# A change to a kernel

A Trainium2 kernel in raw Bass. Each change is traced through the code before it is run; then its result is given, and at the end why.

## The inputs

From the reference program:

~~~python
kernel_name = 'mk_macaron_d1_jaxref_r8_63a2c7'
_drawn_inputs = setup_inputs
def setup_inputs(seed: int=0):
    np.random.seed(seed)
    _w = jnp.asarray
    def _L0_attn_setup():
        import jax, jax.numpy as jnp
        import numpy as np
        HEADS = 16
        DIM_HEAD = 64
        key = jax.random.key(seed)
        ks = jax.random.split(key, 5)
        b, n, dim = (4, 256, 128)
        return {'x': jax.random.normal(ks[0], (b, n, dim), dtype=jnp.float32), 'Wq': jax.random.normal(ks[1], (dim, HEADS * DIM_HEAD), dtype=jnp.float32) * dim ** (-0.5), 'Wkv': jax.random.normal(ks[2], (dim, DIM_HEAD), dtype=jnp.float32) * dim ** (-0.5), 'null_kv': jax.random.normal(ks[3], (DIM_HEAD,), dtype=jnp.float32), 'Wout': jax.random.normal(ks[4], (HEADS * DIM_HEAD, dim), dtype=jnp.float32) * (HEADS * DIM_HEAD) ** (-0.5)}
    _L0_attn_in = _L0_attn_setup()
    def _L0_ffn_setup():
        import jax, jax.numpy as jnp
        import numpy as np
        N_HEADS = 16
        NUM_EXPERTS = 4
        TOP_K = 2
        D_MODEL = 128
        GATE_HID = 128
        key = jax.random.key(seed)
        ks = jax.random.split(key, 12)
        B, T, C, E = (2, 128, D_MODEL, NUM_EXPERTS)
        s = 1.0 / np.sqrt(C)
        return {'hidden_states': jax.random.normal(ks[0], (B, T, C), jnp.float32), 'Wq': jax.random.normal(ks[1], (E, C, C), jnp.float32) * s, 'bq': jnp.zeros((E, C), jnp.float32), 'Wk': jax.random.normal(ks[2], (E, C, C), jnp.float32) * s, 'bk': jnp.zeros((E, C), jnp.float32), 'Wv': jax.random.normal(ks[3], (E, C, C), jnp.float32) * s, 'bv': jnp.zeros((E, C), jnp.float32), 'Wg1': jax.random.normal(ks[4], (C, GATE_HID), jnp.float32) * s, 'bg1': jnp.zeros((GATE_HID,), jnp.float32), 'Wg2': jax.random.normal(ks[5], (GATE_HID, E), jnp.float32) / np.sqrt(GATE_HID), 'bg2': jnp.zeros((E,), jnp.float32), 'Wo': jax.random.normal(ks[6], (C, C), jnp.float32) * s, 'bo': jnp.zeros((C,), jnp.float32)}
    _L0_ffn_in = _L0_ffn_setup()
    _d = {'L0_attn_x': _L0_attn_in['x'], 'L0_attn_Wq': _L0_attn_in['Wq'], 'L0_attn_Wkv': _L0_attn_in['Wkv'], 'L0_attn_null_kv': _L0_attn_in['null_kv'], 'L0_attn_Wout': _L0_attn_in['Wout'], 'L0_ffn_Wq': _L0_ffn_in['Wq'], 'L0_ffn_bq': _L0_ffn_in['bq'], 'L0_ffn_Wk': _L0_ffn_in['Wk'], 'L0_ffn_bk': _L0_ffn_in['bk'], 'L0_ffn_Wv': _L0_ffn_in['Wv'], 'L0_ffn_bv': _L0_ffn_in['bv'], 'L0_ffn_Wg1': _L0_ffn_in['Wg1'], 'L0_ffn_bg1': _L0_ffn_in['bg1'], 'L0_ffn_Wg2': _L0_ffn_in['Wg2'], 'L0_ffn_bg2': _L0_ffn_in['bg2'], 'L0_ffn_Wo': _L0_ffn_in['Wo'], 'L0_ffn_bo': _L0_ffn_in['bo']}
    _x0 = _d['L0_attn_x']
    _d['L0_attn_x'] = jax.random.normal(jax.random.fold_in(jax.random.key(seed), 1), (2, 1024, 128), dtype=_x0.dtype)
    del _x0
    return _d
def setup_inputs(seed=0):
    import zlib
    import numpy as np
    out = dict(_drawn_inputs(seed))
    spreads = {'L0_ffn_bq': (0.0, 0.8),
     'L0_ffn_bk': (0.0, 2.0),
     'L0_ffn_bv': (0.0, 0.1),
     'L0_ffn_bg1': (0.0, 2.0),
     'L0_ffn_bg2': (0.0, 0.8),
     'L0_ffn_bo': (0.0, 0.1)}
    factors = {'L0_ffn_Wg1': 8.0}
    for name, (base, spread) in spreads.items():
        noise = np.random.default_rng([zlib.crc32(name.encode()), seed]).standard_normal(out[name].shape)
        drawn = base * np.exp(spread * noise) if base else spread * noise
        out[name] = jnp.asarray(drawn.astype(out[name].dtype))
    for name, factor in factors.items():
        out[name] = (out[name] * factor).astype(out[name].dtype)
    return out
~~~

## The kernel

This version passes the check below. Parts that the changes do not touch are left out, as marked.

~~~python
from contextlib import ExitStack
import concourse.bass as bass
from concourse import mybir
F32 = mybir.dt.float32
BF16 = mybir.dt.bfloat16
ALU = mybir.AluOpType
ACT = mybir.ActivationFunctionType
AX = mybir.AxisListType.X
P = 128
C = 128
EPS = 1e-5
def build(nc, x_in, a_wq, a_wkv, a_null, a_wout, f_wq, f_bq, f_wk, f_bk, f_wv, f_bv,
          f_wg1, f_bg1, f_wg2, f_bg2, f_wo, f_bo, out):
    B, T, _ = x_in.shape
    NT = T // P
    HALF = 512
    E = f_wq.shape[0]
    FH = 16
    FD = C // FH
    F_SCALE = float(FD) ** -0.5
    UNITS = B * FH
    NB = 4
    SHIFT = 7
    AH, AD = 16, a_wkv.shape[1]
    PAIRS = AH // 2
    A_SCALE = float(AD) ** -0.5
    KEYS = T + 1
# ... lines 28 to 30 left out
    with ExitStack() as ctx:
        def sb(name, shape, dt=F32):
            return ctx.enter_context(nc.sbuf_tensor(name, shape, dt))
        def sem(name):
            return ctx.enter_context(nc.semaphore(name))
        q_parts_dram = nc.dram_tensor("q_parts_dram", [UNITS, 3, FD, T], BF16)
        k_parts_dram = nc.dram_tensor("k_parts_dram", [UNITS, 3, FD, T], BF16)
        o_dram = nc.dram_tensor("o_dram", [UNITS, FD, 2, 4, HALF], F32)
        x = sb("x", [P, B * NT, C])
        xn = sb("xn", [P, NT, C])
        xnT = sb("xnT", [P, B, T])
# ... lines 42 to 45 left out
        eps_col = sb("eps_col", [P, 1])
        w_experts = sb("w_experts", [P, E, 4, C])
        w_mix = sb("w_mix", [P, B, 4, C])
        b_experts = sb("b_experts", [P, 2, E])
        b_mix = sb("b_mix", [P, B, 2])
        wg1 = sb("wg1", [P, C])
        wg2 = sb("wg2", [P, E])
        bg1 = sb("bg1", [P, 1])
# ... lines 54 to 59 stand in the diff
        lg = sb("lg", [P, E])
        g_cmp = sb("g_cmp", [P, E, E])
        g_eq = sb("g_eq", [P, E, E])
        g_s = sb("g_s", [P, 8, E])
        gate = sb("gate", [P, B, E])
        neg_max = sb("neg_max", [P, NB, NT])
        max_parts = sb("max_parts", [P, 32], BF16)
        max_T = sb("max_T", [P, 32], BF16)
        wkv2 = sb("wkv2", [P, 2, AD])
        wout = sb("wout", [P, PAIRS, C])
        null_col = sb("null_col", [P, 1])
        null_sel = sb("null_sel", [P, PAIRS * AH])
        null_out = sb("null_out", [AH, C])
        ident_bf = sb("ident_bf", [P, P], BF16)
        causal = sb("causal", [P, P], BF16)
        wq_pair = sb("wq_pair", [P, 2, 2 * AD])
        a_neg_max = sb("a_neg_max", [P, 2 * NT])
        a_sum = sb("a_sum", [P, 2 * NT])
# ... lines 78 to 84 stand in the diff
            n = 1
            for k in shape:
                n *= k
            words = n if dt == F32 else (n + 1) // 2
            flat = arena[:, at[0]:at[0] + words]
            at[0] += words
            assert at[0] <= ARENA, at[0]
            if dt != F32:
                flat = flat.bitcast(dt)[:, 0:n]
            if len(shape) == 1:
                return flat
            names = "abcdef"[:len(shape)]
            return flat.rearrange(f"p ({' '.join(names)}) -> p {' '.join(names)}", **dict(zip(names, shape)))
        k_a = carve([B, KEYS + 1], BF16)
        k_b = carve([B, KEYS + 1], BF16)
        av = carve([B, NT, AD])
        q_part = carve([3, T], BF16)
        q_rest = carve([T])
        Q_S_AT = at[0]
        q_s = carve([2, 2, 3, T], BF16)
        a_probs = carve([RING, KEYS + 3])
        PROBS_T_AT = at[0]
        probs_T = [carve([2, 4 * (qh + 1), HALF]) for qh in range(2)]
        o_T = carve([PAIRS, T])
        at[0] = PROBS_T_AT
        kvf = carve([KEYS + 1])
        kvr = carve([KEYS + 1])
        at[0] = 0
        qkf = carve([2, T])
        qkr = carve([2, T])
        at[0] = Q_S_AT
        q_stack = carve([NB, T], BF16)
        k_stack = carve([NB, T], BF16)
        v_unit = carve([NB, NT, 32])
# ... lines 119 to 124 stand in the diff
        probs = carve([2 * NT, HALF])
        o_all = carve([B, 2, 2, T])
        num = carve([B, T])
        den = carve([B, T])
        ps = ctx.enter_context(nc.psum_tensor("ps", [P, 8, HALF], F32))
        EXP_BANK = [0, 1, 2] * 5 + [1]
        MAX_BANK = [3, 5]
        PV_BANK = 7
        S_BANK = [3, 0]
        GATE_BANK = [6, 1]
        T_BANK = [5, 6]
        w_loaded = sem("w_loaded")
        aw_loaded = sem("aw_loaded")
        wq_loaded = [sem(f"wq_loaded_{k}") for k in range(2)]
        act_waited = sem("act_waited")
        kv_done = sem("kv_done")
        av_done = sem("av_done")
        av_ready = sem("av_ready")
        kvf_ready = sem("kvf_ready")
        kvr_ready = sem("kvr_ready")
# ... lines 145 to 171 left out
        dve_link = sem("dve_link")
# ... lines 173 to 198 left out
        max_read = sem("max_read")
        max_T_ready = sem("max_T_ready")
        max_link = sem("max_link")
        max_rows = sem("max_rows")
        scores_done = sem("scores_done")
        probs_ready = sem("probs_ready")
        pv_done = sem("pv_done")
# ... lines 206 to 211 stand in the diff
        y_done = sem("y_done")
        x_ready = sem("x_ready")
        out_stored = sem("out_stored")
        N_W = 14
        STEPS = [(qh, hh, 4 * qh + k) for qh in range(2) for hh in range(2) for k in range(4)]
        NS = len(STEPS)
        USES = [[(k, min(4, qt + 1 - k)) for k in range(0, qt + 1, 4)] for _, _, qt in STEPS]
        FIRST_USE = [sum(len(USES[s]) for s in range(t)) for t in range(NS)]
        V0_STEPS = (0, 1)
        Q_STEPS = (3, 6)
        V1_STEPS = (8, 9, 10, 11)
        P0_STEPS = (12, 13)
        Y_STEPS = (13, 14)
        def q_uses(pg, first, h):
# ... lines 226 to 231 stand in the diff
        def _(sp):
            for b in range(B):
                sp.dma_start(x[:, b * NT:(b + 1) * NT, :], x_in[b].rearrange("(t p) c -> p t c", p=P)).then_inc(x_loaded[b], 16)
            for k, w in enumerate((f_wq, f_wk, f_wv)):
                sp.dma_start(w_experts[:, :, k, :], w.rearrange("e c d -> c e d")).then_inc(w_loaded, 16)
            sp.dma_start(w_experts[:, :, 3, :], f_bv.unsqueeze(0).broadcast_to([P, E, C])).then_inc(w_loaded, 16)
            with nc.allow_non_contiguous_dma(reason="biases onto partitions"):
                sp.dma_start(b_experts[:, 0, :], f_bq.rearrange("e c -> c e")).then_inc(w_loaded, 16)
                sp.dma_start(b_experts[:, 1, :], f_bk.rearrange("e c -> c e")).then_inc(w_loaded, 16)
            sp.dma_start(wg1[:, :], f_wg1).then_inc(w_loaded, 16)
            sp.dma_start(wg2[:, :], f_wg2).then_inc(w_loaded, 16)
# ... lines 243 to 248 stand in the diff
                sp.dma_start(null_col[h * AD:(h + 1) * AD, :], a_null.unsqueeze(1)).then_inc(aw_loaded, 16)
            sp.dma_start(wout[:, :, :], a_wout.rearrange("(p q) c -> q p c", q=P)).then_inc(aw_loaded, 16)
            sp.sem_inc(max_rows, 16)
            def store_parts(f, b):
                for i, part_ready in enumerate((part1_ready, part2_ready, part3_ready)):
                    sp.wait_ge(part_ready, 4 * f + 4)
                    for k, dram in enumerate((q_parts_dram, k_parts_dram)):
                        sp.dma_start(dram.ap()[b * FH:(b + 1) * FH, i],
                                     parts[:, k, i, :]).then_inc(parts_stored, 16)
            def load_stacks(g, u, ul, first):
# ... lines 259 to 261 left out
                sp.dma_start(q_stack[0:72, g, :],
                             q_parts_dram.ap()[bass.ds(ul, 1)].rearrange("u i d t -> u (i d) t").broadcast_to([3, 3 * FD, T])
                             ).then_inc(stacks_loaded[g], 16)
                for j in range(3):
                    sp.dma_start(k_stack[24 * j:24 * j + 24, g, :],
                                 k_parts_dram.ap()[bass.ds(ul, 1), j].broadcast_to([3, FD, T])).then_inc(stacks_loaded[g], 16)
            def store_o(g, u, ul):
                sp.wait_ge(o_ready, u + 1)
                for q in range(4):
                    sp.dma_start(o_dram.ap()[bass.ds(ul, 1), :, :, q, :].rearrange("u d k c -> (u d k) c"),
                                 o_unit[32 * q:32 * q + 2 * FD, g % 2, :]).then_inc(o_stored[g % 2], 16)
# ... lines 273 to 279 left out
            def ffn(ph):
                for b in range(B):
                    store_parts(ph * B + b, b)
                    sp.wait_ge(parts_stored, 96 * (B * ph + b + 1))
                    if b == 0:
                        sp.wait_ge(stacks_clear, 5 * ph + 4)
                        for g in range(NB):
                            load_stacks(g, ph * UNITS + g, g, ph == 0)
                max_rows_in(0, ph * UNITS)
                def load_o(b, u0, u1, stored):
                    for par in range(2):
                        sp.wait_ge(o_stored[par], 32 * UNITS * ph + 64 * ((stored + 1 - par) // 2))
                    sp.dma_start(o_all[(u0 - b * FH) * FD:(u1 - b * FH) * FD, b].rearrange("p k a t -> p (k a t)"),
                                 o_dram.ap()[u0:u1].rearrange("u d k q c -> (u d) (k q c)")).then_inc(o_loaded[b], 16)
                def body(ul, first, last):
                    for g in range(NB):
                        u = ph * UNITS + ul + g
                        if not (last and g == NB - 1):
                            max_rows_in((g + 1) % NB, u + 1)
                        if isinstance(ul, int) and ul == HB * NB and g == 0:
                            load_o(0, 0, FH, ul - 1)
                        if last and g == 1:
                            load_o(1, FH, UNITS - NB, ul)
                        if not (first and g == 0):
                            store_o((g - 1) % NB, u - 1, ul + g - 1)
                        if not last:
                            load_stacks(g, u + NB, ul + g + NB, False)
                body(0, True, False)
                with sp.Fori(1, HB) as i:
                    body(i * NB, False, False)
# ... lines 310 to 316 stand in the diff
                sp.dma_start(wq_pair[:, par, :], a_wq[:, bass.ds(pl * 2 * AD, 2 * AD)]).then_inc(wq_loaded[par], 16)
            def build_q_s(par, pg):
                sp.wait_ge(q3_ready, 2 * pg + 2)
                if not isinstance(pg, int) or pg >= 2:
                    sp.wait_ge(a_scores, NS * pg - NS)
                for hh in range(2):
                    rows = slice(hh * AD, (hh + 1) * AD)
                    sp.dma_start(q_s[AD:P, par, hh, :, :], q_part[rows, :, :]).then_inc(q_s_loaded[par], 16)
                    sp.dma_start(q_s[0:AD, par, hh, 0:2, :], q_part[rows, 0:2, :]).then_inc(q_s_loaded[par], 16)
                    sp.dma_start(q_s[0:AD, par, hh, 2, :], q_part[rows, 0, :]).then_inc(q_s_loaded[par], 16)
# ... lines 327 to 336 left out
                            nxt = pl + k + 2
                            load_wq(k, pg + 2, nxt % PAIRS if isinstance(nxt, int) else nxt)
                for b in range(B):
                    body(b, 0, False)
                    with sp.Fori(1, PAIRS // 2 - 1) as i:
                        body(b, i * 2, False)
                    body(b, PAIRS - 2, b == B - 1)
            ffn(0)
# ... lines 345 to 353 stand in the diff
            nc.gpsimd.memset(tri[:, :, :], 1.0).then_inc(const_ready, 1)
            pool.wait_ge(const_ready, 2)
            nc.gpsimd.affine_select(out=ident[:, :], in_=ident[:, :], compare_op=ALU.is_equal, fill=0.0, base=0,
                                    pattern=[[-1, P]], channel_multiplier=1).then_inc(const_ready, 1)
            nc.gpsimd.affine_select(out=tri[:, :, :], in_=tri[:, :, :], compare_op=ALU.is_ge, fill=0.0, base=-1,
                                    pattern=[[1, E], [-1, E]], channel_multiplier=0).then_inc(const_ready, 1)
            nc.gpsimd.memset(max_parts[:, :], 0.0).then_inc(const_ready, 1)
            pool.wait_ge(const_ready, 5)
# ... lines 362 to 371 left out
            def split(f):
                for c in range(4):
                    k, s = c // 2, slice((c % 2) * HALF, (c % 2 + 1) * HALF)
                    pool.wait_ge(part1_ready, 4 * f + c + 1)
                    nc.gpsimd.tensor_tensor(qkr[:, k, s], qkf[:, k, s], parts[:, k, 0, s], ALU.subtract).then_inc(rest_ready, 1)
                for c in range(4):
                    k, s = c // 2, slice((c % 2) * HALF, (c % 2 + 1) * HALF)
                    pool.wait_ge(part2_ready, 4 * f + c + 1)
                    nc.gpsimd.tensor_tensor(parts[:, k, 2, s], qkr[:, k, s], parts[:, k, 1, s], ALU.subtract).then_inc(part3_ready, 1)
            def prepare(g, u, ul, first):
# ... lines 382 to 386 left out
                nc.gpsimd.tensor_copy(v_unit[:, g, :, 0:2 * FD:2],
                                      v_all[:, bass.ds(ul, 1), :, :].rearrange("p u k d -> p (u k) d")).then_inc(v_unit_ready, 1)
                wait(v_unit_ready, u + 1)
            def clear_stacks(ph):
# ... lines 391 to 398 left out
                nc.gpsimd.memset(v_unit[:, :, :, 1:2 * FD:2], 1.0).then_inc(stacks_clear, 1)
                pool.wait_ge(stacks_clear, 5 * ph + 5)
            def ffn(ph):
                clear_stacks(ph)
                if ph == 0:
                    pool.wait_ge(aw_loaded, 16 * 5)
                    for h in range(2):
                        nc.gpsimd.tensor_copy(null_sel[h * AD:(h + 1) * AD, h:h + (PAIRS - 1) * (AH + 2) + 1:AH + 2],
                                              null_col[h * AD:(h + 1) * AD, :].broadcast_to([AD, PAIRS])).then_inc(const_ready, 1)
                        pool.wait_ge(const_ready, 10 + h)
                for b in range(B):
                    split(ph * B + b)
                    if b == 0:
                        pool.wait_ge(part3_ready, 4 * (ph * B + 1))
                        pool.wait_ge(v_ready, 2 * (ph * B + 1))
                        for g in range(NB - 1):
                            prepare(g, ph * UNITS + g, g, ph == 0)
                pool.wait_ge(part3_ready, 4 * B * (ph + 1))
                pool.wait_ge(v_ready, 2 * B * (ph + 1))
                def sums():
                    pool.wait_ge(o_loaded[0], 16 * (ph + 1))
                    for g in range(2):
                        s = slice(g * HALF, (g + 1) * HALF)
                        for kind, total in ((1, den), (0, num)):
                            nc.gpsimd.tensor_tensor(total[:, 0, s], o_all[:, 0, kind, 0, s], o_all[:, 0, kind, 1, s],
                                                    ALU.add).then_inc(den_ready, 1)
                    pool.wait_ge(den_ready, 4 * (ph + 1))
                def body(ul, last):
                    for g in range(NB):
                        if not last or g == 0:
                            prepare((g - 1) % NB, ph * UNITS + ul + g - 1 + NB, ul + g - 1 + NB, False)
# ... lines 430 to 434 left out
                for i in range(HB, UNITS // NB):
                    body(i * NB, i == UNITS // NB - 1)
                for g in range(2):
                    s = slice(g * HALF, (g + 1) * HALF)
                    pool.wait_ge(den_rec, 2 * ph + g + 1)
                    nc.gpsimd.tensor_tensor(num[:, 0, s], num[:, 0, s], den[:, 0, s], ALU.mult).then_inc(on_ready[0], 1)
            def q_third(pg, h):
                s = slice(h * HALF, (h + 1) * HALF)
# ... lines 443 to 445 left out
            def normalize(pg, t):
                n = 1 + (STEPS[t][2] + 1) * P
                wait(a_rsum_ready, NS * pg + t + 1)
                nc.gpsimd.tensor_scalar(a_probs[:, t % RING, 1:n], a_probs[:, t % RING, 1:n], a_rsum[:, t:t + 1], 1.0,
                                        ALU.mult, ALU.mult).then_inc(a_normed, 1)
# ... lines 451 to 467 left out
        def _(act):
            act.wait_ge(eps_ready, 1)
            act.sem_inc(probs_ready, TB)
            def norm_std(n, b):
                act.wait_ge(mv_ready, n + 1)
                nc.scalar.activation(rstd[:, b * NT:(b + 1) * NT], mean_var[:, b * NT:(b + 1) * NT, 1], ACT.Sqrt,
                                     bias=eps_col[:, 0:1]).then_inc(std_ready, 1)
            def norm_T(n, b, bank=0):
                for h in range(2):
                    act.wait_ge(xT_done, 2 * n + h + 1)
                    nc.scalar.activation(xnT[:, b, h * HALF:(h + 1) * HALF], ps[:, bank + h, :], ACT.Copy,
                                         accum_out=tok_sum[:, b, h:h + 1]).then_inc(xnT_ready, 1)
            def hidden(f):
                act.wait_ge(hid_done, f + 1)
                nc.scalar.activation(hid[:, :], ps[:, GATE_BANK[f % 2], 0:1].to_broadcast([P, P]), ACT.Relu, bias=bg1[:, 0:1],
                                     scale=1.0 / T).then_inc(hid_ready, 1)
# ... lines 484 to 486 left out
            def split(f):
                for c in range(4):
                    k, s = c // 2, slice((c % 2) * HALF, (c % 2 + 1) * HALF)
# ... lines 490 to 493 left out
                for c in range(4):
                    k, s = c // 2, slice((c % 2) * HALF, (c % 2 + 1) * HALF)
# ... lines 496 to 513 left out
            def q_first(pg, par, h):
                if h == 0 and (not isinstance(pg, int) or pg >= 1):
                    act.wait_ge(q_s_loaded[1 - par], 48 * (pg - 1 - (1 - par)) + 96)
                act.wait_ge(proj_done, 2 * pg + h + 1)
                nc.scalar.activation(q_part[:, 0, h * HALF:(h + 1) * HALF], ps[:, PV_BANK, :], ACT.Copy,
                                     scale=A_SCALE).then_inc(q1_ready, 1)
            def q_second(pg, h, k):
                act.wait_ge(pv_bank_free, k + 1)
                nc.scalar.activation(q_part[:, 1, h * HALF:(h + 1) * HALF], q_rest[:, h * HALF:(h + 1) * HALF],
                                     ACT.Copy).then_inc(q2_ready, 1)
            def a_exps(pg, t):
# ... lines 525 to 531 left out
                nc.scalar.activation(a_probs[:, t % RING, 0:n],
                                     ps[:, S_BANK[t % 2]:S_BANK[t % 2] + (n + HALF - 1) // HALF, :].rearrange("p a b -> p (a b)")[:, 0:n],
                                     ACT.Exp, bias=a_neg_max[:, t:t + 1], accum_out=a_sum[:, t:t + 1]).then_inc(a_exp, 1)
# ... lines 535 to 542 left out
            def p0_evac(b, h, bank):
# ... lines 544 to 546 left out
                nc.scalar.activation(p0_T[:, h * HALF:(h + 1) * HALF], ps[0:AH, bank, :], ACT.Copy).then_inc(p0T_ready, 1)
            def attention():
# ... lines 549 to 565 left out
                nc.scalar.activation(null_out[:, :], ps[0:AH, 5, 0:C], ACT.Copy).then_inc(null_ready, 1)
# ... lines 567 to 597 left out
            def evacuate(g, u):
                act.wait_ge(pv_done, NT // 2 * u + NT // 2)
                act.wait_ge(o_stored[g % 2], 32 * (u - g % 2))
# ... lines 601 to 609 left out
            def ffn(ph):
# ... lines 611 to 624 left out
                def body(ul, first):
                    for g in range(NB):
                        exps(g, ph * UNITS + ul + g, first and g == 0)
                body(0, True)
                with act.Fori(1, UNITS // NB) as i:
                    body(i * NB, False)
                evacuate(NB - 1, ph * UNITS + UNITS - 1)
# ... lines 632 to 635 left out
        def _(dve):
            made = [0]
            def link(ins):
                made[0] += 1
                ins.then_inc(dve_link, 1)
                dve.wait_ge(dve_link, made[0])
            nc.vector.memset(eps_col[:, :], EPS).then_inc(eps_ready, 1)
            dve.sem_inc(max_read, 2)
            def norm(n, b):
                if n < B:
                    dve.wait_ge(x_loaded[b], 16)
                else:
                    dve.wait_ge(x_ready, 2 * (n - B) + 2)
                for t in range(b * NT, (b + 1) * NT):
                    ins = nc.vector.bn_stats(stats[:, t, :], x[:, t, :])
                link(ins)
# ... lines 652 to 656 left out
                    dve.wait_ge(xT_done, 2 * n)
                link(nc.vector.reciprocal(rstd[:, b * NT:(b + 1) * NT], rstd[:, b * NT:(b + 1) * NT]))
                for t in range(b * NT, (b + 1) * NT):
                    ins = nc.vector.tensor_scalar(xn[:, t % NT, :], x[:, t, :], mean_var[:, t, 0:1], rstd[:, t:t + 1],
                                                  ALU.subtract, ALU.mult)
                    if t % 4 == 3:
                        ins.then_inc(xn_ready, 1)
# ... lines 664 to 670 stand in the diff
                own = lg[:, :].unsqueeze(2).broadcast_to([P, E, E])
                nc.vector.tensor_tensor(g_cmp[:, :, :], other, own, ALU.is_gt)
                link(nc.vector.tensor_tensor(g_eq[:, :, :], other, own, ALU.is_equal))
                link(nc.vector.tensor_tensor(g_eq[:, :, :], g_eq[:, :, :], tri[:, :, :], ALU.mult))
                link(nc.vector.tensor_tensor(g_cmp[:, :, :], g_cmp[:, :, :], g_eq[:, :, :], ALU.add))
                nc.vector.reduce_sum(g_s[:, 2, :], g_cmp[:, :, :], AX)
                link(nc.vector.reduce_max(g_s[:, 3, 0:1], lg[:, :], AX))
                link(nc.vector.tensor_scalar(g_s[:, 4, :], g_s[:, 2, :], 1.5, None, ALU.is_lt))
                nc.vector.tensor_scalar(g_s[:, 0, :], lg[:, :], g_s[:, 3, 0:1], None, ALU.subtract).then_inc(gexp_in, 1)
                dve.wait_ge(gexp_out, f + 1)
                link(nc.vector.tensor_tensor(g_s[:, 5, :], g_s[:, 1, :], g_s[:, 4, :], ALU.mult))
                link(nc.vector.reduce_sum(g_s[:, 6, 0:1], g_s[:, 5, :], AX))
                link(nc.vector.reciprocal(g_s[:, 7, 0:1], g_s[:, 6, 0:1]))
                link(nc.vector.tensor_scalar(gate[:, b, :], g_s[:, 5, :], g_s[:, 7, 0:1], None, ALU.mult))
                wm = w_mix[:, b].rearrange("p k d -> p (k d)")
                bm = b_mix[:, b, :]
                for e in range(E):
# ... lines 688 to 690 left out
                    if e == 0:
                        nc.vector.tensor_scalar(bm, be, ge, None, ALU.mult)
                        link(nc.vector.tensor_scalar(wm, we, ge, None, ALU.mult))
                    else:
                        nc.vector.scalar_tensor_tensor(bm, be, ge, bm, ALU.mult, ALU.add)
                        ins = nc.vector.scalar_tensor_tensor(wm, we, ge, wm, ALU.mult, ALU.add)
                        if e < E - 1:
                            link(ins)
                        else:
                            ins.then_inc(mix_ready, 1)
            def project(f, b):
                dve.wait_ge(mix_ready, f + 1)
                for c in range(4):
                    k, s = c // 2, slice((c % 2) * HALF, (c % 2 + 1) * HALF)
# ... lines 705 to 708 left out
                    nc.vector.tensor_scalar(qkf[:, k, s], ps[:, 2 + c, :], b_mix[:, b, k:k + 1], None, ALU.add).then_inc(qkf_ready, 1)
                for g in range(2):
                    dve.wait_ge(vproj_done, 2 * f + g + 1)
                    for t in range(4):
                        ins = nc.vector.tensor_tensor(
                            v_all[:, b * FH:(b + 1) * FH, 4 * g + t, :],
                            ps[:, 6 + g, t * C:(t + 1) * C].rearrange("p (h d) -> p h d", d=FD),
                            w_mix[:, b, 3, :].rearrange("p (h d) -> p h d", d=FD), ALU.add)
# ... lines 717 to 725 left out
                dve.wait_ge(max_link, 2 * u + 1)
                nc.vector.tensor_tensor(max_parts[:, NT:2 * NT], neg_max[:, g, :], max_parts[:, 0:NT], ALU.subtract).then_inc(max_link, 1)
                dve.wait_ge(max_link, 2 * u + 2)
                dve.wait_ge(max_rows, 128 * u + 16)
                nc.vector.transpose(max_T[:, :], max_parts[:, :]).then_inc(max_T_ready, 1)
            def recip_0(ph, g):
                dve.wait_ge(den_ready, 4 * (ph + 1))
# ... lines 733 to 744 stand in the diff
                    dve.wait_ge(y_done, 2 * f + g + 1)
                    n = f if f < B else f + B
                    if 2 * n + g:
                        dve.wait_ge(x_ready, 2 * n + g)
                    nc.vector.tensor_tensor(ytmp[:, :, :], ps[:, g, :].rearrange("p (t c) -> p t c", c=C),
                                            bo[:, :].unsqueeze(1).broadcast_to([P, 4, C]), ALU.add).then_inc(dve_link, 1)
                    made[0] += 1
                    dve.wait_ge(dve_link, made[0])
                    nc.vector.scalar_tensor_tensor(xs, ytmp[:, :, :], 0.5, xs, ALU.mult, ALU.add).then_inc(x_ready, 1)
            def keys_in(b):
                if b:
                    dve.wait_ge(keys_ready, b)
                for h in range(2):
                    dve.wait_ge(kv_done, 2 * b + h + 1)
                    ins = nc.vector.tensor_copy(kvf[:, 1 + h * HALF:1 + (h + 1) * HALF], ps[:, 2 + h, :])
                nc.vector.tensor_copy(kvf[:, 0:1], null_col[:, :]).then_inc(kvf_ready, 1)
# ... lines 761 to 765 left out
            def q_rests(pg, h):
                if h == 0 and (not isinstance(pg, int) or pg >= 1):
                    dve.wait_ge(q3_ready, 2 * pg)
                dve.wait_ge(q1_ready, 2 * pg + h + 1)
                s = slice(h * HALF, (h + 1) * HALF)
                nc.vector.scalar_tensor_tensor(q_rest[:, s], ps[:, PV_BANK, :], A_SCALE, q_part[:, 0, s], ALU.mult,
                                               ALU.subtract).then_inc(pv_bank_free, 1)
            def a_maximum(pg, t):
                n = 1 + (STEPS[t][2] + 1) * P
                dve.wait_ge(a_scores, NS * pg + t + 1)
                nc.vector.tensor_reduce(a_neg_max[:, t:t + 1],
                                        ps[:, S_BANK[t % 2]:S_BANK[t % 2] + (n + HALF - 1) // HALF, :].rearrange("p a b -> p (a b)")[:, 0:n],
                                        AX, ALU.max, negate=True).then_inc(a_max, 1)
            def a_recip(pg, b, pl, t):
                qh, hh, qt = STEPS[t]
                dve.wait_ge(a_exp, NS * pg + t + 1)
                nc.vector.reciprocal(a_rsum[:, t:t + 1], a_sum[:, t:t + 1]).then_inc(a_rsum_ready, 1)
                dve.wait_ge(a_rsum_ready, NS * pg + t + 1)
                nc.vector.tensor_tensor(p0[:, b, qt, bass.ds(2 * pl + hh, 1)], a_probs[:, t % RING, 0:1], a_rsum[:, t:t + 1],
                                        ALU.mult).then_inc(p0_ready, 1)
# ... lines 786 to 793 left out
            def o_evac(pg, pl, qh):
                dve.wait_ge(apv_done, 2 * pg + qh + 1)
                nc.vector.tensor_scalar(o_T[:, bass.ds(pl, 1), qh * HALF:(qh + 1) * HALF].rearrange("p a b -> p (a b)"),
                                        ps[:, PV_BANK, :], 1.0, None, ALU.mult).then_inc(pv_bank_free, 1)
            def add_out(b, g, bank):
                dve.wait_ge(ay_done, 2 * b + g + 1)
                xs = x[:, b * NT + 4 * g:b * NT + 4 * g + 4, :].rearrange("p t c -> p (t c)")
                nc.vector.tensor_tensor(xs, ps[:, bank, :], xs, ALU.add).then_inc(x_ready, 1)
            def attention():
# ... lines 803 to 807 left out
                def body(b, pl, switch, first, last):
                    for k in range(2):
# ... lines 810 to 812 left out
                        for t in range(NS):
# ... lines 814 to 824 left out
                            if t - 1 in Q_STEPS and not (last and k == 1):
                                q_rests(pg + 1, Q_STEPS.index(t - 1))
# ... lines 827 to 847 left out
            def ffn(ph):
# ... lines 849 to 854 left out
                gating(ph * B + 1, 1)
                project(ph * B + 1, 1)
                with dve.Fori(0, HB) as i:
                    for g in range(NB):
                        maxima(g, ph * UNITS + i * NB + g)
                for i in range(HB, UNITS // NB):
                    for g in range(NB):
# ... lines 862 to 876 stand in the diff
            attention()
            ffn(1)
# ... lines 879 to 885 stand in the diff
                    for t in range(4):
                        ins = nc.tensor.transpose(ps[:, bank + h, t * P:(t + 1) * P], xn[:, 4 * h + t, :], ident[:, :])
                    ins.then_inc(xT_done, 1)
            def gates(n, f, b):
                pe.wait_ge(xnT_ready, 2 * n + 2)
                for h in range(2):
                    ins = nc.tensor.matmul(ps[:, GATE_BANK[b], 0:1], wg1[:, :], tok_sum[:, b, h:h + 1], start=h == 0, stop=h == 1)
# ... lines 893 to 895 left out
            def project(f, b):
# ... lines 897 to 900 left out
                for c in range(4):
                    nc.tensor.matmul(ps[:, 2 + c, :], w_mix[:, b, c // 2, :], xnT[:, b, (c % 2) * HALF:(c % 2 + 1) * HALF],
                                     start=True, stop=True).then_inc(qk_done, 1)
                for g in range(2):
                    for t in range(4):
                        ins = nc.tensor.matmul(ps[:, 6 + g, t * C:(t + 1) * C], xnT[:, b, (4 * g + t) * P:(4 * g + t + 1) * P],
                                               w_mix[:, b, 2, :], start=True, stop=True)
                    ins.then_inc(vproj_done, 1)
            def max_tile(g, u, t):
# ... lines 910 to 914 left out
                for h in range(2):
                    ins = nc.tensor.matmul(ps[:, bank + h, :], q_stack[:, g, t * P:(t + 1) * P],
                                           k_stack[:, g, h * HALF:(h + 1) * HALF], start=True, stop=True)
                ins.then_inc(max_scores, 1)
            def score_tile(g, u, kt, h):
# ... lines 920 to 926 left out
                ins = nc.tensor.matmul(ps[:, bank, :], k_stack[:, g, kt * P:(kt + 1) * P],
                                       q_stack[:, g, h * HALF:(h + 1) * HALF], start=True, stop=True)
# ... lines 929 to 940 left out
            def unit(g, u, first, ahead):
                for kt in range(NT):
                    score_tile(g, u, kt, 0)
                    if kt < NT - SHIFT and ahead > 0:
                        max_tile((g + 1) % NB, u + 1, SHIFT + kt)
                    elif kt >= NT - SHIFT and ahead > 1:
                        max_tile((g + 2) % NB, u + 2, kt - (NT - SHIFT))
                    score_tile(g, u, kt, 1)
                    if kt % 2 == 1:
                        j = kt // 2 - 1
                        if j >= 0:
                            values(g, u, j)
                        elif not first:
                            values((g - 1) % NB, u - 1, NT // 2 - 1)
# ... lines 955 to 963 stand in the diff
                if b:
                    pe.wait_ge(kvf_ready, b)
                    pe.wait_ge(av_ready, b)
                for h in range(2):
                    nc.tensor.matmul(ps[:, 2 + h, :], wkv2[:, :, :].rearrange("p a b -> p (a b)"), xnT[:, b, h * HALF:(h + 1) * HALF],
                                     start=True, stop=True).then_inc(kv_done, 1)
                for t in range(NT):
                    ins = nc.tensor.matmul(ps[:, 4, t * AD:(t + 1) * AD], xnT[:, b, t * P:(t + 1) * P], wkv2[:, 0, :],
                                           start=True, stop=True)
                ins.then_inc(av_done, 1)
            def queries(pg, k, b, par, h):
                if h == 0:
                    pe.wait_ge(wq_loaded[par], 8 * (pg - par) + 16)
                if not isinstance(pg, int) or k > 0:
                    pe.wait_ge(pv_bank_free, k)
                nc.tensor.matmul(ps[:, PV_BANK, :], wq_pair[:, par, :], xnT[:, b, h * HALF:(h + 1) * HALF],
                                 start=True, stop=True).then_inc(proj_done, 1)
            def a_score_tile(pg, b, par, t):
                qh, hh, qt = STEPS[t]
                n = 1 + (qt + 1) * P
                if t == 0:
                    pe.wait_ge(q_s_loaded[par], 48 * (pg - par) + 96)
                if t >= 2 or not isinstance(pg, int) or pg >= 1:
                    pe.wait_ge(a_exp, NS * pg + t - 1)
                cols = slice(qt * P, (qt + 1) * P)
                for c0 in range(0, n, HALF):
                    c1 = min(n, c0 + HALF)
                    m0, m1 = max(c0, 1 + qt * P), c1
                    bank = S_BANK[t % 2] + c0 // HALF
                    passes = [(q_s[:, par, hh, k, cols], key[:, b, c0:c1], 0, c1 - c0) for k, key in enumerate((k_a, k_a, k_b))]
# ... lines 994 to 1009 left out
            def a_values(pg, b, qh, k0, part):
# ... lines 1011 to 1017 left out
                for kt in (2 * part, 2 * part + 1):
                    q0 = max(0, kt - 4 * qh) * P
                    for hh in range(2):
                        ins = nc.tensor.matmul(ps[hh * AD:(hh + 1) * AD, PV_BANK, q0:HALF], av[:, b, kt, :],
                                               probs_T[qh][:, hh, kt, q0:HALF], start=kt == 0, stop=kt == nk - 1)
# ... lines 1023 to 1030 left out
            def outputs(b, g, bank):
                for t in range(4):
                    tok = slice((4 * g + t) * P, (4 * g + t + 1) * P)
                    for p in range(PAIRS):
                        nc.tensor.matmul(ps[:, bank, t * C:(t + 1) * C], o_T[:, p, tok], wout[:, p, :], start=p == 0, stop=False)
                    ins = nc.tensor.matmul(ps[:, bank, t * C:(t + 1) * C], p0_T[:, tok], null_out[:, :], start=False, stop=True)
                ins.then_inc(ay_done, 1)
            def attention():
# ... lines 1039 to 1043 left out
                for p in range(PAIRS):
                    ins = nc.tensor.matmul(ps[0:AH, 5, 0:C], null_sel[:, p * AH:(p + 1) * AH], wout[:, p, :],
# ... lines 1046 to 1050 left out
                def body(b, pl, switch, first, last):
                    for k in range(2):
# ... lines 1053 to 1057 left out
                        for t in range(NS):
# ... lines 1059 to 1063 left out
                            if t in V0_STEPS and not (first and k == 0):
                                if switch and k == 1 and t == V0_STEPS[0]:
                                    pe.wait_ge(x_ready, 2 * B + 2 * b)
# ... lines 1067 to 1079 left out
                            if turn and t in Y_STEPS:
# ... lines 1081 to 1083 left out
                                else:
                                    pe.wait_ge(x_ready, 2 * B + 2 * b - 1)
# ... lines 1086 to 1108 left out
            def ffn(ph):
# ... lines 1110 to 1119 left out
                u0 = ph * UNITS
                for t in range(NT):
                    max_tile(0, u0, t)
                for t in range(SHIFT):
                    max_tile(1, u0 + 1, t)
                for g in range(NB):
                    unit(g, u0 + g, g == 0, NB)
                with pe.Fori(1, UNITS // NB - 1) as i:
                    for g in range(NB):
                        unit(g, i * NB + (u0 + g), False, NB)
                for g in range(NB):
                    unit(g, u0 + UNITS - NB + g, False, NB - 1 - g)
                values(NB - 1, u0 + UNITS - 1, NT // 2 - 1)
                finish(ph, 0)
                if ph == 0:
                    norm_T(B, 0, 5)
                    pe.wait_ge(xnT_ready, 2 * B + 2)
                    queries(0, 0, 0, 0, 0)
                    keys(0)
                    queries(0, 1, 0, 0, 1)
                finish(ph, 1)
            ffn(0)
            attention()
            ffn(1)
_INS = ["L0_attn_x", "L0_attn_Wq", "L0_attn_Wkv", "L0_attn_null_kv", "L0_attn_Wout", "L0_ffn_Wq", "L0_ffn_bq", "L0_ffn_Wk",
        "L0_ffn_bk", "L0_ffn_Wv", "L0_ffn_bv", "L0_ffn_Wg1", "L0_ffn_bg1", "L0_ffn_Wg2", "L0_ffn_bg2", "L0_ffn_Wo", "L0_ffn_bo"]
def kernel(**inputs):
    import numpy as _np
    import concourse.bacc as _bacc
    from concourse import mybir as _mybir
    from concourse.bass_utils import run_bass_kernel_spmd as _run
# ... lines 1151 to 1161 left out
~~~

## The check

Each version is built for the chip and then run in the instruction-level simulator with its race detector on. The run must end, and the outputs must be finite and agree with the reference within bounds. A version can fail by a data race, a semaphore race, a deadlock, NaN or inf, wrong values, a read of memory that it has not written, or a refusal by the build. The simulator fills memory that was never written with NaN and refuses most reads of bytes that still belong to an earlier tile.

## Change 1, to the kernel above

~~~diff
--- before.py
+++ after.py
@@ -54,6 +54,7 @@
         bg2 = sb("bg2", [P, E])
         wo = sb("wo", [P, C])
         bo = sb("bo", [P, C])
+        wo_last = sb("wo_last", [P, C])
         tok_sum = sb("tok_sum", [P, B, 2])
         hid = sb("hid", [P, P])
         tri = sb("tri", [P, E, E])
@@ -78,7 +79,7 @@
         a_rsum = sb("a_rsum", [P, 2 * NT])
         p0 = sb("p0", [P, B, NT, AH])
         p0_T = sb("p0_T", [AH, T])
-        ARENA = 159 * 256 + 128
+        ARENA = 158 * 256 + 64
         arena = sb("arena", [P, ARENA])
         at = [0]
         def carve(shape, dt=F32, pattern=None, **dims):
@@ -119,6 +120,9 @@
         parts = carve([2, 3, T], BF16)
         v_all = carve([UNITS, NT, FD])
         o_unit = carve([2, HALF])
+        o_last = carve([4, T // 4])
+        num_last = carve([T // 4])
+        den_last = carve([T // 4])
         ytmp = carve([4, C])
         assert at[0] <= PROBS_T_AT
         at[0] = PROBS_T_AT
@@ -206,6 +210,8 @@
         o_ready = sem("o_ready")
         o_stored = [sem(f"o_stored_{g}") for g in range(2)]
         o_loaded = [sem(f"o_loaded_{b}") for b in range(B)]
+        last_loaded = sem("last_loaded")
+        last_ready = sem("last_ready")
         den_ready = sem("den_ready")
         den_rec = sem("den_rec")
         on_ready = [sem(f"on_ready_{b}") for b in range(B)]
@@ -226,6 +232,7 @@
             return (2 if first else 4 * pg + 1) + h
         N_USES = sum(len(v) for v in USES)
         HB = FH // NB + 1
+        LR = NB * FD
         TB = 2 * NT
         block = ctx.enter_context(nc.Block())
         @block.sync
@@ -243,6 +250,8 @@
             sp.dma_start(bg1[:, :], f_bg1.unsqueeze(1)).then_inc(w_loaded, 16)
             sp.dma_start(bg2[:, :], f_bg2.unsqueeze(0).broadcast_to([P, E])).then_inc(w_loaded, 16)
             sp.dma_start(wo[:, :], f_wo).then_inc(w_loaded, 16)
+            for k in range(4):
+                sp.dma_start(wo_last[k * LR:(k + 1) * LR, :], f_wo[P - LR:P, :]).then_inc(w_loaded, 16)
             sp.dma_start(bo[:, :], f_bo.unsqueeze(0).broadcast_to([P, C])).then_inc(w_loaded, 16)
             for h in range(2):
                 sp.dma_start(wkv2[:, h, :], a_wkv).then_inc(aw_loaded, 16)
@@ -310,7 +319,13 @@
                 for i in range(HB, UNITS // NB):
                     body(i * NB, False, i == UNITS // NB - 1)
                 store_o(NB - 1, (ph + 1) * UNITS - 1, UNITS - 1)
-                load_o(1, UNITS - NB, UNITS, UNITS)
+                for par in range(2):
+                    sp.wait_ge(o_stored[par], 32 * UNITS * (ph + 1))
+                for k in range(4):
+                    s = slice((k % 2) * (T // 4), (k % 2 + 1) * (T // 4))
+                    sp.dma_start(o_last[k * LR:(k + 1) * LR, :, :],
+                                 o_dram.ap()[UNITS - NB:UNITS].rearrange("u d k q c -> (u d) (k q) c")[:, k // 2::2, s]
+                                 ).then_inc(last_loaded, 16)
             def load_wq(par, pg, pl):
                 if not isinstance(pg, int) or pg >= 2:
                     sp.wait_ge(proj_done, 2 * pg - 2)
@@ -345,9 +360,11 @@
             attention()
             ffn(1)
             for b in range(B):
-                sp.wait_ge(x_ready, 4 * B + 2 * b + 2)
-                sp.dma_start(out[b].rearrange("(t p) c -> p t c", p=P), x[:, b * NT:(b + 1) * NT, :]).then_inc(out_stored, 16)
-            sp.wait_ge(out_stored, 16 * B)
+                for g in range(2):
+                    sp.wait_ge(x_ready, 4 * B + 2 * b + g + 1)
+                    sp.dma_start(out[b].rearrange("(t p) c -> p t c", p=P)[:, 4 * g:4 * g + 4, :],
+                                 x[:, b * NT + 4 * g:b * NT + 4 * g + 4, :]).then_inc(out_stored, 16)
+            sp.wait_ge(out_stored, 32 * B)
         @block.gpsimd
         def _(pool):
             nc.gpsimd.memset(ident[:, :], 1.0).then_inc(const_ready, 1)
@@ -664,7 +681,7 @@
             def gating(f, b):
                 dve.wait_ge(logits_done, f + 1)
                 if f == 0:
-                    dve.wait_ge(w_loaded, 16 * 12)
+                    dve.wait_ge(w_loaded, 16 * 16)
                     dve.wait_ge(const_ready, 5)
                 link(nc.vector.tensor_tensor(lg[:, :], ps[:, GATE_BANK[b], 8:8 + E], bg2[:, :], ALU.add))
                 other = lg[:, :].unsqueeze(1).broadcast_to([P, E, E])
@@ -733,12 +750,18 @@
                 s = slice(g * HALF, (g + 1) * HALF)
                 nc.vector.reciprocal(den[:, 0, s], den[:, 0, s]).then_inc(den_rec, 1)
             def normalize_1(ph, g):
-                dve.wait_ge(o_loaded[1], 32 * (ph + 1))
-                s = slice(g * HALF, (g + 1) * HALF)
-                link(nc.vector.tensor_tensor(den[:, 1, s], o_all[:, 1, 1, 0, s], o_all[:, 1, 1, 1, s], ALU.add))
-                nc.vector.tensor_tensor(num[:, 1, s], o_all[:, 1, 0, 0, s], o_all[:, 1, 0, 1, s], ALU.add)
-                link(nc.vector.reciprocal(den[:, 1, s], den[:, 1, s]))
-                nc.vector.tensor_tensor(num[:, 1, s], num[:, 1, s], den[:, 1, s], ALU.mult).then_inc(on_ready[1], 1)
+                dve.wait_ge(o_loaded[1], 16 * (ph + 1))
+                s, r = slice(g * HALF, (g + 1) * HALF), slice(0, P - LR)
+                link(nc.vector.tensor_tensor(den[r, 1, s], o_all[r, 1, 1, 0, s], o_all[r, 1, 1, 1, s], ALU.add))
+                nc.vector.tensor_tensor(num[r, 1, s], o_all[r, 1, 0, 0, s], o_all[r, 1, 0, 1, s], ALU.add)
+                link(nc.vector.reciprocal(den[r, 1, s], den[r, 1, s]))
+                nc.vector.tensor_tensor(num[r, 1, s], num[r, 1, s], den[r, 1, s], ALU.mult).then_inc(on_ready[1], 1)
+            def normalize_last(ph):
+                dve.wait_ge(last_loaded, 64 * (ph + 1))
+                link(nc.vector.tensor_tensor(den_last[:, :], o_last[:, 2, :], o_last[:, 3, :], ALU.add))
+                nc.vector.tensor_tensor(num_last[:, :], o_last[:, 0, :], o_last[:, 1, :], ALU.add)
+                link(nc.vector.reciprocal(den_last[:, :], den_last[:, :]))
+                nc.vector.tensor_tensor(num_last[:, :], num_last[:, :], den_last[:, :], ALU.mult).then_inc(last_ready, 1)
             def finish(f, b):
                 for g in range(2):
                     xs = x[:, b * NT + 4 * g:b * NT + 4 * g + 4, :]
@@ -862,15 +885,15 @@
                         maxima(g, ph * UNITS + i * NB + g)
                     if i < HB + 2:
                         recip_0(ph, i - HB)
+                for g in range(2):
+                    normalize_1(ph, g)
                 finish(ph * B, 0)
                 if ph == 0:
                     norm(B, 0)
-                normalize_1(ph, 0)
+                    q_rests(0, 0)
+                normalize_last(ph)
                 if ph == 0:
-                    q_rests(0, 0)
                     keys_in(0)
-                normalize_1(ph, 1)
-                if ph == 0:
                     q_rests(0, 1)
                 finish(ph * B + 1, 1)
             ffn(0)
@@ -879,7 +902,7 @@
         @block.tensor
         def _(pe):
             pe.wait_ge(const_ready, 5)
-            pe.wait_ge(w_loaded, 16 * 12)
+            pe.wait_ge(w_loaded, 16 * 16)
             def norm_T(n, b, bank=0):
                 for h in range(2):
                     pe.wait_ge(xn_ready, 2 * n + h + 1)
@@ -955,9 +978,17 @@
             def finish(ph, b):
                 for g in range(2):
                     pe.wait_ge(on_ready[b], 2 * ph + g + 1)
+                    if b:
+                        pe.wait_ge(last_ready, ph + 1)
+                        pe.wait_ge(x_ready, 8 * ph + 2)
                     for t in range(4):
-                        ins = nc.tensor.matmul(ps[:, g, t * C:(t + 1) * C], num[:, b, (4 * g + t) * P:(4 * g + t + 1) * P],
-                                               wo[:, :], start=True, stop=True)
+                        k, rows = 4 * g + t, P - LR if b else P
+                        ins = nc.tensor.matmul(ps[:, g, t * C:(t + 1) * C], num[0:rows, b, k * P:(k + 1) * P],
+                                               wo[0:rows, :], start=True, stop=not b)
+                        if b:
+                            r = slice(k // 2 * LR, (k // 2 + 1) * LR)
+                            ins = nc.tensor.matmul(ps[:, g, t * C:(t + 1) * C], num_last[r, (k % 2) * P:(k % 2 + 1) * P],
+                                                   wo_last[r, :], start=False, stop=True)
                     ins.then_inc(y_done, 1)
             def keys(b):
                 pe.wait_ge(xnT_ready, 2 * (2 + b) + 2)
~~~

### Trace

1. The diff, in order.
- New SBUF tensor `wo_last` [P, C]. `ARENA` falls from 40832 to 40512 words.
- New carves `o_last` (1024 words), `num_last` and `den_last` (256 each), placed before `ytmp`.
- New semaphores `last_loaded`, `last_ready`. `LR = NB * FD` = 32.
- SP: four DMAs of `f_wo[96:128]` into the 32-row blocks of `wo_last`, counted on `w_loaded`.
- SP: the second `load_o(1, ...)` becomes four DMAs into `o_last`.
- SP: output stores go per half; final wait 32*B.
- DVE and PE wait for `w_loaded` at 256.
- DVE: `normalize_1` covers rows 0..95; new `normalize_last`; the tail order changes.
- PE `finish`: for b = 1, waits on `last_ready` and `x_ready`, and a K = 96 plus a K = 32 matmul per token tile.

2. Space. Is the arena still large enough? With T = 1024, B = 2, AD = 64: `k_a` 1026, `k_b` 1026, `av` 1024, `q_part` 1536, `q_rest` 1024 give `Q_S_AT` = 5636. `q_s` is 6144, giving 11780. `a_probs` is RING*1028, and RING is on no printed line. The top is 11780 + 1028*RING + 20480, both for attention (12288 + 8192) and for ffn (8192 + 8192 + 2048 + 2048). The old arena of 40832 allows RING up to 8. RING 8 gives 40484, and 40484 <= 40512. The sizing of the old constant also points to 8.
The assert below `PROBS_T_AT`: 2048 + 2048 + 1024 + 3072 + 2048 + 1024 + 1024 + 256 + 256 + 512 = 13312, so the end is 18948. With RING 8, `PROBS_T_AT` is 20004. RING 7 would give 18976, still enough. Total SBUF falls by 1280 bytes and rises by 512 per partition, so it shrinks.

3. Aliasing. `o_last` is at 16900..17924, `num_last` to 18180, `den_last` to 18436, `ytmp` to 18948. All lie inside `a_probs` (slots 4 to 6), clear of `q_s`, which ends at 11780. Can the first `a_probs` writes of attention hit them early? The exponential's bias is `a_neg_max`, written by DVE's `a_maximum`, which comes after DVE's `finish(1, 1)`. That one waits for `y_done`, so the PE reads of `num_last` are complete too. In phase 1 the `o_last` DMA waits for all `o_stored`, which hang on `o_ready` and phase-1 PE work after attention. No overlap in time appears.

4. Weight counting. The DMAs on `w_loaded` are 3 + 1 + 2 + 2 + 2 + 1 + 4 + 1 = 16, so 256 is the full count for DVE and PE. ACT's printed use of `bg1` follows `hid_done`, from a PE that has waited. `N_W = 14` matches neither count and no printed line uses it. Other waits on omitted lines cannot be judged.

5. First load of b = 1. `load_o(1, 16, 28, 28)` writes rows 0..95 and waits for `o_stored[par]` at 1024*ph + 64*14 for each parity: units 0..27 hold 14 of each parity at 64 apiece. One DMA per phase gives 16*(ph+1) on `o_loaded[1]`, which is the new wait. `normalize_1` touches only rows 0..95, so unwritten rows 96..127 stay unread.

6. Last load. The waits 1024*(ph+1) cover 16 units per parity, including 31, whose `store_o` is issued just before. Is the slice of `(k q)` right? `load_o` maps q to 2a + h, where a is the partial and h the token half. Index 4*kind + 2a + h with `k // 2::2` gives h, 2+h, 4+h, 6+h: numerator a0, a1, denominator a0, a1. `normalize_last` adds 2 and 3 for the denominator, 0 and 1 for the numerator, which matches. Block k holds tokens 512*(k//2) + 256*(k%2) = 256k. Both sides have shape [32, 4, 256]. Four DMAs give 64 per phase, as waited.

7. Matmul indices. Tile 0 reads rows 0..31, columns 0..127; tile 3 reads rows 32..63, columns 128..255; tile 7 reads rows 96..127, columns 128..255, which is token 896. `wo_last[r]` holds wo rows 96..127 in each block. Both operands start at the same 0/32/64/96 partition, positions which the Trainium skill's TensorE page permits.

8. Accumulation. Does a later `start=True` damage an earlier sum? The PSUM page says it clears bits, not data, over the bank. Each K = 96 opener is followed at once by its K = 32 closer on the same columns, and only then does the next opener come, so each closer finds its bits set and adds. Finished columns keep their data.

9. Row tiles in one bank. The same page warns that writes from different row tiles into one bank at the same time can collide, measured for tiles of one tiling mode. Here two 32-row matmuls never adjoin: a K = 96 matmul from partition 0 stands between them. The K = 96 array footprint is not stated, and for r = 96..127 it might leave the fourth row group free. Matmuls start and complete in program order, but that alone does not rule out overlap across tiles. This remains a residual doubt, not a shown fault.

10. Bank reuse. Formerly `on_ready[1]` followed DVE's `finish(.., 0)`, ordering the rewrite of banks 0 and 1. `normalize_1` now runs before it, so that implication is lost. The replacement is `pe.wait_ge(x_ready, 8 * ph + 2)`. `x_ready` counts 2 per `finish` and 2 per batch in attention: 1,2 then 3,4, attention 5..8, then 9,10 and 11,12. Thresholds 2 and 10 are reached after both halves of b = 0 have been read. `last_ready` also comes after that `finish` in DVE order.

11. Deadlock. DVE stands in `normalize_1` before `finish(.., 0)`; it needs SP's load, which needs ACT evacuations and PE values; all `maxima` are already issued, so nothing there waits for DVE. `q_rests(0, 0)` needs `q1_ready`, from PE `queries(0, ...)` after PE `finish(0, 0)` and `norm_T`; none needs `last_ready`. It frees bank 7, so `queries(.., 1)` proceeds. `normalize_last` then needs only SP. `keys_in(0)` before `q_rests(0, 1)` keeps its old order. PE `finish(0, 1)` comes last. The printed lines form no cycle.

12. Moved writes. `q_rests(0, 0)` writes `q_rest` at 4612..5636, beyond `qkf`/`qkr` (0..4096). `kvf` lies over `probs`, and `keys_in` comes after `normalize_last`, whose load required every unit stored, so every PE read of `probs` is over.

13. DVE hazards. In `normalize_last` the denominator sum is linked before the reciprocal, and the reciprocal is linked before the product. The numerator sum is issued before the linked reciprocal on a FIFO engine, so it is done by then. Inputs start in one quadrant.

14. Output. `4 * B + 2 * b + g + 1` gives 9, 10, 11, 12, each matching the half stored. Four stores give 64 = `32 * B`.

15. Weighing. Counts, indices and the layout split agree, and the lost bank ordering is restored. The riskiest new access is the `finish` matmul for b = 1 into banks 0 and 1, closed against DVE by the `x_ready` wait. The row-tile mix and the omitted lines leave some doubt. The forecast is a pass.

Verdict before the run: it passes the check (chance of passing: 80 in 100).

### Result

The version failed with a data race.

~~~text
PsumBankConflict: PSUM bank conflict (core 0): PE WRITE(ps) and the earlier PE WRITE(ps) both use PSUM bank 0, partitions 0-31, and nothing orders them: the earlier instruction is PE instruction #1614 and engine PE is only synchronized with PE instructions through #1599. PSUM collision: two Tensor Engine matmuls from different row tiles (stationary operands at SBUF partitions 0 and 32, tiling mode 32x128) write the same PSUM bank quadrant (partitions 0-127 and 0-127) without ordering. The PE array runs different row tiles of one tiling mode concurrently; on trn2 this is NRT error 1004 (PSUM_COLLISION) at 4 or more fp32 columns per matmul and silently wrong sums at 1-2 columns.
Prior Instruction I-10302 :  PE Matmult out=[dt.float32@ps_set+128:[[4096, 128], [1, 128]]] in=[dt.float32@wo_last_set:[[128, 32], [1, 128]], dt.float32@arena_set+18052:[[40512, 32], [1, 128]]] start_tensor_calc=False stop_tensor_calc=True tile_size=(32, 128) tile_position=(0, 0) 
Current Instruction I-10304 :  PE Matmult out=[dt.float32@ps_set+256:[[4096, 128], [1, 128]]] in=[dt.float32@wo_last_set+4096:[[128, 32], [1, 128]], dt.float32@arena_set+1314308:[[40512, 32], [1, 128]]] start_tensor_calc=False stop_tensor_calc=True tile_size=(32, 128) tile_position=(32, 0) 
~~~

## Trying a fix

Step 9 raised this risk but leaned on the K = 96 matmul standing between two 32-row ones. The message shows that it orders nothing. In `finish(0, 1)` with g = 0, the earlier closer is t = 1: `ps` + 128, `num_last` at 17924 + 128 = 18052, row tile 0. The current one is t = 2: `ps` + 256, `wo_last` + 32 * 128 = 4096, arena 32 * 40512 + 17924 = 1314308, row tile 32. Both write bank 0. The added `r = slice(k // 2 * LR, (k // 2 + 1) * LR)` changes tiles there; g = 1 repeats it with 64 and 96 in bank 1. A repair needs PE to wait for the t = 1 closer's completion in each bank. Separate banks would also require a different evacuation.

~~~diff
--- before.py
+++ after.py
@@ -213,4 +213,5 @@
         last_loaded = sem("last_loaded")
         last_ready = sem("last_ready")
+        row_tile_done = sem("row_tile_done")
         den_ready = sem("den_ready")
         den_rec = sem("den_rec")
@@ -990,4 +991,7 @@
                             ins = nc.tensor.matmul(ps[:, g, t * C:(t + 1) * C], num_last[r, (k % 2) * P:(k % 2 + 1) * P],
                                                    wo_last[r, :], start=False, stop=True)
+                            if t == 1:
+                                ins.then_inc(row_tile_done, 1)
+                                pe.wait_ge(row_tile_done, 2 * ph + g + 1)
                     ins.then_inc(y_done, 1)
             def keys(b):
~~~

The t = 1 closer is the last one on its row tile in the bank, and its increment precedes the wait, so the wait cannot block. The counts are 1, 2, then 3, 4 over the phases. `y_done` stays on t = 3. Bank 0 in phase 1 is already separated by `x_ready`. The patch takes one semaphore and no SBUF. The risk is a later fault in attention or phase 1 that this early stop hid; a pass is likely. Chance of passing: 85 in 100.

The patched version passed the check.

The run confirms that a PE wait after the t = 1 closer ends the conflict in both banks and phases, and that no second fault was hidden behind it; it was not run on a chip. The patch cures the fault and keeps the split. The wait does block PE until the t = 1 closer has completed; what it cannot do is deadlock. It also holds back the t = 2 opener, which is not one of the reported pair; the reported pair would be ordered as well by a wait just before the t = 2 closer, which was not run. "it orders nothing" is shown for the check only.

## Why change 1 failed

The rule that decides the case stands in the message and on the Trainium skill's PSUM page: different row tiles of one tiling mode may not write one bank quadrant concurrently, even in disjoint columns. Before the change, one K = 128 matmul per token tile left no smaller row tiles to separate.

For a chip, page and message give error 1004 at 4 or more columns, and here there are 128. Whether the intervening K = 96 matmul would keep the pair apart on a chip was not run, so harm is unclear.

The trace in hindsight. Step 9 had the right rule, then set it aside because "a K = 96 matmul from partition 0 stands between them", and called the rest "a residual doubt". That an intervening matmul of another size orders two row tiles was assumed, and the step itself granted that program order does not exclude overlap. Step 7 had already listed rows 0..31 for tile 0 and 32..63 for tile 3. Listing `r` beside `ps[:, g, t * C:(t + 1) * C]` for every k shows two row tiles per bank, with no PE wait after the ones at the head of g.

Step 15 named the bank reuse against DVE as the riskiest access, though the PE writes against each other were.

Step 13 leans on FIFO issue for completion. Its result stands because of the link: the reciprocal is issued after the numerator sum, and DVE waits for its increment before the product.

To carry over. When a change splits a contraction into matmuls whose operands start at different 32-partition blocks, list row tile and PSUM bank for each matmul. Two row tiles of one mode in one bank quadrant need a semaphore wait or an explicit drain between them, or separate banks; do not count a matmul of another size between them as that order.
